# A change to a kernel

A Trainium2 kernel in raw Bass. Each change is traced through the code before it is run; then its result is given, and at the end why.

## The inputs

From the reference program:

~~~python
kernel_name = 'mk_gnn_preln_d2_gnn_r64_2a3422'
~~~

The reference program's inputs, by name, type and shape:

~~~text
x: float32 [100000, 128]
src: int32 [50000]
dst: int32 [50000]
edge_weight: float32 [50000]
L0_gnn_Ws: float32 [3, 128, 128]
L0_gnn_att_src: float32 [3, 128]
L0_gnn_att_dst: float32 [3, 128]
L0_gnn_bias: float32 [3, 128]
L1_gnn_We0: float32 [256, 128]
L1_gnn_be0: float32 [128]
L1_gnn_Wn0: float32 [256, 128]
L1_gnn_bn0: float32 [128]
L1_gnn_We1: float32 [384, 128]
L1_gnn_be1: float32 [128]
L1_gnn_Wn1: float32 [256, 128]
L1_gnn_bn1: float32 [128]
L1_gnn_We2: float32 [384, 128]
L1_gnn_be2: float32 [128]
L1_gnn_Wn2: float32 [256, 128]
L1_gnn_bn2: float32 [128]
~~~

## The kernel

This version passes the check below. Parts that the changes do not touch are left out, as marked.

~~~python
import numpy as np
import concourse.bass as bass
from concourse import mybir
from contextlib import ExitStack
N = 100000
E = 50000
C = 128
P = 128
U = 4
GE = -(-E // (P * U))
EP = GE * P * U
NB = GE * U * 2
# ... lines 13 to 30 left out
SG = 7
# ... lines 32 to 34 left out
ER, ED = 18, 14
assert W % MW == 0 and C % MW == 0 and WM * (N + 1) < 1 << 24 and MAPP * MAPN == N and TP * TU == TAIL and BP * BJ == NB and BP <= P and (NM - 1) * P * MU + LP * MU == N and LP <= P and GE % SG == 0 and all(sum(n) == GE and min(n) >= 4 for n in SIZES) and sum(NORM_SIZES) == GE
LAYERS = 3
# ... lines 38 to 44 left out
UE = 6
# ... lines 46 to 87 left out
def after(eng, sem, g, back=1):
    if g.i is not None or g.c >= back:
        eng.wait_ge(sem, g.count(1 - back))
def after_dma(eng, sem, g, each=16, since=0):
    if g.i is not None or g.c - since >= g.un:
        eng.wait_ge(sem, g.uses(0, each, since))
def after_dma_of(eng, sems, g, back, each=16, since=0):
    if g.i is not None or g.c - since >= back:
        old = g.before(back)
        eng.wait_ge(sems[old.slot], old.uses(1, each, since))
# ... lines 98 to 110 left out
def build(nc, x, edges, edge_w, dst_rows, src_lookups, bnd_rows, bnd_cols, bnd_numbers, slot_numbers, node_numbers,
# ... lines 112 to 115 left out
    V, S, T, Q = nc.vector, nc.scalar, nc.tensor, nc.gpsimd
# ... lines 117 to 132 left out
    dots = dram("dots", [2, EP])
# ... lines 134 to 139 left out
    with ExitStack() as ctx:
        def sb(name, shape, dt=f32, c=None):
            return (c or ctx).enter_context(nc.sbuf_tensor(name, shape, dt))
        settled = {}
        in_phase = []
        def sem(name):
            in_phase.append(nc.alloc_semaphore(name=name))
            return in_phase[-1]
# ... lines 148 to 152 left out
        def settle(eng):
            if eng.engine not in settled:
                settled[eng.engine] = nc.alloc_semaphore(name=f"settled_{len(settled)}")
            eng.sem_inc(settled[eng.engine], 1)
        def sems(name, n=4):
            return [sem(f"{name}{k}") for k in range(n)]
        banks = [ctx.enter_context(nc.psum_tensor(f"bank{k}", [P, U, P], f32)) for k in range(8)]
        flat_banks = [b[:, :, :].rearrange("p u e -> p (u e)") for b in banks]
# ... lines 161 to 164 left out
        ident = sb("ident", [P, P])
# ... lines 166 to 171 left out
        v_own = sb("v_own", [C, LAYERS, 2])
# ... lines 173 to 179 left out
        s_el = sem("edges_loaded")
# ... lines 181 to 186 left out
        with ExitStack() as c1:
# ... lines 188 to 204 left out
            before = sb("before", [GE, 1], f32, c1)
# ... lines 206 to 234 left out
            with nc.Block() as block:
# ... lines 236 to 354 left out
                def _(pe):
# ... lines 356 to 373 left out
                    T.transpose(banks[4][0:1, 1, 0:GE], all_kept[:, U * P - 1:U * P], ident[0:GE, 0:GE]).then_inc(s_tr, 1)
                    pe.wait_ge(s_dv, mark["opened"])
                    T.transpose(banks[5][0:GE, 0, 0:1], open_first[:, 0:GE], ident[0:1, 0:1]).then_inc(s_tr, 1)
# ... lines 377 to 396 left out
                def _(sp):
                    sp.dma_start(first_numbers[:, :], node_numbers).then_inc(s_nl, 16)
                    sp.dma_start(ident[:, :], eye).then_inc(s_ey, 16)
# ... lines 400 to 423 left out
        def norm_sems(name):
            return {k: sem(f"{name}_{k}") for k in ("stats", "moments", "var", "root", "rstd", "shift", "done")}
# ... lines 426 to 428 left out
        def norm_vector_a(v, z, t, rows, n, p, u):
            for k in range(u):
                last = V.bn_stats(t["st"][0:p, k, :], rows[0:p, k, :])
            last.then_inc(z["stats"], 1)
            v.wait_ge(z["stats"], n)
# ... lines 434 to 439 left out
        def norm_scalar_a(a, z, t, n, p, u):
            a.wait_ge(z["var"], n)
            S.activation(t["sc"][0:p, 1, 0:u], t["sc"][0:p, 0, 0:u], ACT.Sqrt).then_inc(z["root"], 1)
# ... lines 443 to 456 left out
        x_ld = sems("x_loaded", MR)
        norm_step, shifted, done1, done2 = (sem(k) for k in ("norm_step", "norm_shifted", "nodes_normed", "mid_nodes_normed"))
        h_st, g_st, r_st = sems("h_stored", 2), sems("h2_stored", 2), [sems(f"rows_stored{m}_", 2) for m in range(5)]
        d_t0, d_c0, c_t0, c_c0 = (sem(k) for k in ("d_transposed", "d_copied", "c_transposed", "c_copied"))
        d_mm, d_sg, d_ad, d_tr, d_rw = (sems(f"d_{k}", 3) for k in ("product", "gate", "added", "back", "rows"))
        c_mm, c_re, c_tr, c_rw = (sems(f"c_{k}", 3) for k in ("product", "relu", "back", "rows"))
        p_gx, p_rs = (sems(f"p_{k}", UX) for k in ("gathered", "rows_stored"))
        slots_set, p_mp = sem("node_slots_set"), sem("p_mapped")
        with ExitStack() as c2:
# ... lines 466 to 497 left out
            with nc.Block() as block:
                @block.sync
                def _(sp):
                    def load(g):
# ... lines 502 to 506 left out
                    def store(to, of, ready, landed, first=0):
                        def fn(g):
                            sp.wait_ge(ready, g.count())
# ... lines 510 to 561 left out
                def _(pe):
                    def enter(bank, of, ready, copied, made):
                        def fn(g):
                            p = parts(g)
                            pe.wait_ge(ready, g.count())
# ... lines 567 to 612 left out
                def _(a):
                    with nc.allow_non_contiguous_dma("slots of every node, beside its row"):
                        a.dma_start(tables[0][:, C:W], node_slots).then_inc(slots_set, 16)
                    def apply(k_, done, rows, to, landed, entered):
                        def fn(g):
                            p, t = parts(g), scales_of(g, k_)
                            a.wait_ge(shifted, g.c // MG + k_ * LN_LAG // MG + 1)
# ... lines 620 to 629 left out
                    def enter(bank, to, made, copied, used, back):
                        def fn(g):
# ... lines 632 to 634 left out
                            S.activation(to[g][:, :, 0:p], bank[:, :, 0:p], ACT.Copy).then_inc(copied, 1)
# ... lines 636 to 661 left out
                def _(v):
# ... lines 663 to 668 left out
                    def stats(k_, rows, loaded):
# ... lines 670 to 683 left out
                    def scales(g):
# ... lines 685 to 706 left out
                    def newton(g):
# ... lines 708 to 716 left out
                    def shifts(g):
# ... lines 718 to 720 left out
                        V.scalar_tensor_tensor(out=s[3], in0=s[3], scalar=-0.5, in1=s[2], op0=ALU.mult, op1=ALU.mult)\
                         .then_inc(shifted, 1)
# ... lines 723 to 730 left out
                    def stored(g, landed):
                        if g.i is not None or g.c >= 2:
                            v.wait_ge(landed[g.c % 2], g.value(g.c // 2 * 16, UN // 2 * 16))
                    def rows_of(m):
                        def fn(g):
                            p = parts(g)
                            v.wait_ge(d_tr[m], g.count())
                            if m < 2:
                                stored(g, r_st[m])
# ... lines 740 to 745 left out
                    def zrows_of(m):
                        def fn(g):
                            p = parts(g)
                            v.wait_ge(c_tr[m], g.count())
                            stored(g, r_st[2 + m])
# ... lines 751 to 756 left out
                    unrolled(v, GT, [(LAG_P[m] + 1, add(m)) for m in range(3)]
                             + [(1, newton), (0, stats(0, xm, x_ld))]
                             + [(LAG_B[0], rows_of(0)), (1, newton), (LAG_B[1], rows_of(1)), (LAG_B[2], rows_of(2))]
                             + [(16, stats(1, mid, None)), (LAG_ZB[0], zrows_of(0)), (1, newton), (LAG_ZB[1], zrows_of(1)),
                                (1, shifts), (LAG_ZB[2], zrows_of(2)), (0, scales)], UN, (scales, newton, shifts))
# ... lines 762 to 764 left out
        def flat(groups, work):
            work = [([g + lag for g in range(groups)] if isinstance(lag, int) else lag, fn) for lag, fn in work]
            for s in range(1 + max(steps[-1] for steps, _ in work)):
                for steps, fn in work:
                    for g in range(groups):
                        if steps[g] == s:
                            fn(g)
        def ready(eng, sem, n):
            if n > 0:
                eng.wait_ge(sem, n)
        def of_ring(name, n, shape=(P, U, P), dt=f32, c=None):
            return [sb(f"{name}{k}", list(shape), dt, c) for k in range(n)]
        def group_rows(t, g):
            return t[g * P * U:(g + 1) * P * U, :].rearrange("(p u) c -> p u c", p=P)
        def landed(eng, sem, g, each=16):
            eng.wait_ge(sem[g % len(sem)], (g // len(sem) + 1) * each)
        def left(eng, sem, g, each=16):
            if g >= len(sem):
                landed(eng, sem, g - len(sem), each)
        def all_landed(eng, sem, groups, each=16):
            for g in range(max(0, groups - len(sem)), groups):
                landed(eng, sem, g, each)
# ... lines 787 to 814 stand in the diff
                            n_norm[0] += 1
                            ins.then_inc(norm_step, 1)
                        def norm_seen():
                            v.wait_ge(norm_step, n_norm[0])
                        def tiles_of(g):
                            s = g // SG
                            return st[s % 2], [ms[s % 2][:, k, :] for k in range(4)]
                        def stats(g):
                            landed(v, ld, g)
                            for u in range(U):
                                norm(V.bn_stats(st[g // SG % 2][:, g % SG * U + u, :], rows[g % ER][:, u, :]))
                        def scales(g):
                            if g not in ends:
                                return
                            t, (a_, b_, y_, f_) = tiles_of(g)
                            ready(v, done, SG * (g // SG - 1))
# ... lines 831 to 844 left out
                        def newton(g):
                            if g not in ends:
# ... lines 847 to 852 left out
                            norm(V.scalar_tensor_tensor(out=y_, in0=a_, scalar=1.5, in1=y_, op0=ALU.add, op1=ALU.mult))
                            norm_seen()
                        def shifts(g):
                            if g not in ends:
                                return
# ... lines 858 to 868 stand in the diff
                            m, i = ms[g // SG % 2], g % SG * U
                            if g % SG == 0:
# ... lines 871 to 877 stand in the diff
                        def copy(g):
                            a.wait_ge(turned, g + 1)
                            ready(a, dotted, g - 1)
                            S.activation(hT[g % 2][:, :], flat_banks[g % 2], ACT.Copy).then_inc(copied, 1)
                        flat(GE, [(ED, apply), (ED + 1, copy)])
                    @block.tensor
# ... lines 884 to 899 stand in the diff
                            for u in range(U):
                                t = g * U + u
                                ready(q, done, t * (GE - 8) // (FIRST * U))
                                q.indirect_dma_start(
# ... lines 904 to 907 left out
        def gat_pass(l, rows_before, gathered_before):
# ... lines 909 to 913 left out
            ends = [b - 1 for b in begins[1:]]
# ... lines 915 to 923 left out
            scale_at = step_behind(lambda g: ends[block_of[g]] + 10)
            def later(n):
                return [s + n for s in scale_at]
            normal_at = step_behind(lambda g: scale_at[norm_ends[norm_of[g]]] + 9)
            XR, OR = FIRST if l == 0 else SB + 13, 9
            G0 = len(rows_before)
# ... lines 930 to 935 stand in the diff
                                                               ("raw_loaded", XQ)))
            sl, dl = sems(f"g{l}_scalars_loaded", 2), sems(f"g{l}_dots_stored", 2)
            decay_st = sems(f"g{l}_decays_stored", 3)
            pre_ld, pre_v, pre_p, pre_st, far_ld = (sem(f"g{l}_{k}") for k in (
# ... lines 940 to 945 stand in the diff
            rl, ns = sem(f"g{l}_last_marks_loaded"), sems(f"g{l}_norm_rows_stored", 3)
            norm_step, normed = sem(f"g{l}_norm_step"), sem(f"g{l}_normed")
            n_pre, n_seg, n_norm = [0], [0], [0]
            marks = {}
            with ExitStack() as c2:
                xs, xo = rows_before or of_ring(f"g{l}_xs", XR, c=c2), of_ring(f"g{l}_xo", OR, c=c2)
                gb = of_ring(f"g{l}_gb", 4, (P, U * P), c=c2)
                xw, acc = of_ring(f"g{l}_xw", 3, c=c2), of_ring(f"g{l}_acc", 3, (C, U * P), c=c2)
                so = of_ring(f"g{l}_so", 2, (P, UA, P), c=c2) if UA else None
                th, xn = of_ring(f"g{l}_th", 2, c=c2) if last_layer else None, of_ring(f"g{l}_xn", XN, c=c2)
                xh = None if last_layer else of_ring(f"g{l}_xh", 3, c=c2)
                xr = of_ring(f"g{l}_xr", XQ, c=c2) if last_layer else None
                half_ident = sb(f"g{l}_half_ident", [P, P], f32, c2) if last_layer else None
                if last_layer:
                    hn = of_ring(f"g{l}_hn", 3, c=c2)
                    marked = sb(f"g{l}_marked", [P, NT], f32, c2)
# ... lines 962 to 968 stand in the diff
                    return sizes[s] * U
                def tiles(s):
                    return slice(begins[s] * U, begins[s + 1] * U)
                zz = of_ring(f"g{l}_zz", 2, (P, ST), c=c2)
                sc, ee = of_ring(f"g{l}_sc", 2, (ST, 2, P), c=c2), of_ring(f"g{l}_ee", 2, (ST, 3, P), c=c2)
                ev, ex = of_ring(f"g{l}_ev", 2, (ST, 3, P), c=c2), of_ring(f"g{l}_ex", 2, (ST, 3, P), c=c2)
                mx, ls = of_ring(f"g{l}_mx", 2, (ST, P + 1), c=c2), of_ring(f"g{l}_ls", 2, (ST, P + 1), c=c2)
                t0, t1, pr, inv, gm = (of_ring(f"g{l}_{k}", 2, (ST, P), c=c2) for k in ("t0", "t1", "pr", "inv", "gm"))
                mc, lc = sb(f"g{l}_mc", [1, NT + 1], f32, c2), sb(f"g{l}_lc", [1, NT + 1], f32, c2)
                pc = of_ring(f"g{l}_pc", 2, (1, ST), c=c2)
                cols = of_ring(f"g{l}_cols", 3, (P, 2, ST), c=c2)
# ... lines 980 to 989 left out
                with nc.Block() as block:
                    @block.vector
                    def _(v):
# ... lines 993 to 1001 left out
                        if last_layer:
                            pre(V.tensor_scalar(half_ident[:, :], ident[:, :], 0.5, None, ALU.mult))
# ... lines 1004 to 1089 left out
                        def sum_carry(g):
                            if g not in ends:
# ... lines 1092 to 1100 left out
                        def shares(g):
                            if g not in ends:
# ... lines 1103 to 1122 left out
                        def columns(g):
                            if g not in ends:
# ... lines 1125 to 1127 left out
                            ready(v, scaled, begins[max(0, s - 2)])
                            ready(v, selfed, begins[max(0, s - 2)])
                            step(V.tensor_copy(cols[s % 3][:, :, 0:rows(s)], banks[7][:, 0:2, 0:rows(s)]))
                            marks["columns", s] = n_seg[0]
                        def source_dots(g):
                            landed(v, gx, g, 16 * U)
                            s = block_of[g]
                            ready(v, pb, 6 * (s - 2) + 1)
                            ready(v, sdot, g)
                            if l == 0:
                                V.tensor_copy(look[:, g * U:(g + 1) * U, :], xs[g % XR][:, :, C:C + MW]).then_inc(looked, 1)
                            for u in range(U):
                                i = (g - begins[s]) * U + u
                                last = V.tensor_tensor_reduce(out=junk[:, u, :], in0=xs[g % XR][:, u, 0:C], in1=v_src[:, l, :],
                                                              scale=1.0, scalar=0.0, op0=ALU.mult, op1=ALU.add,
                                                              accum_out=zz[s % 2][:, i:i + 1])
                            last.then_inc(sdot, 1)
# ... lines 1145 to 1155 stand in the diff
                        def sum_edges(g):
                            v.wait_ge(turned, g + 1)
                            landed(v, gl, g)
                            ready(v, product, g - 2)
                            ready(v, summed, g)
                            V.tensor_tensor_scan(acc[g % 3][:, :], gb[g % 4][:, :], flat_banks[g % 2],
                                                 acc[(g - 1) % 3][:, U * P - 1:U * P] if g else 0.0, ALU.mult, ALU.add)\
                             .then_inc(summed, 1)
                        def new_rows(g):
                            v.wait_ge(tanh, g + 1)
                            v.wait_ge(half, g + 1)
                            left(v, rl_, g)
                            ready(v, back, g - 3)
# ... lines 1169 to 1175 left out
                        def stats(g):
# ... lines 1177 to 1180 left out
                        def scales(g):
# ... lines 1182 to 1185 left out
                            t, (a_, b_, y_, f_) = st[s % 2][:, 0:n, :], (ms[s % 2][:, k, 0:n] for k in range(4))
                            mask = marked[:, norm_begins[s] * U:norm_begins[s + 1] * U]
                            v.wait_ge(rl, 16)
                            ready(v, normed, norm_begins[max(0, s - 1)])
# ... lines 1190 to 1214 left out
                        flat(GE, ([] if last_layer else [(later(6), new_rows)])
                             + [(6, logits), (7, arguments), (8, sum_carry), (9, columns), (5, source_dots), (later(1), add_self),
                                  (6, max_carry), (7, sums), (8, shares), (later(3), sum_edges)]
                             + ([(later(8), stats), (later(8), scales)] if last_layer else []))
                    @block.sync
                    def _(sp):
                        def load_own_scalars(g):
                            if g == 0:
                                for k in range(2):
                                    sp.dma_start(own_s[:, k, :], dots[k:k + 1, :].rearrange("a (g e) -> (a g) e", g=GE))\
# ... lines 1225 to 1235 left out
                        def load_scalars(g):
# ... lines 1237 to 1240 left out
                            ready(sp, ab, s - 1)
# ... lines 1242 to 1244 left out
                        def store_decays(g):
                            if g not in ends:
# ... lines 1247 to 1250 left out
                        def load_decays(g):
                            landed(sp, decay_st, block_of[g])
                            ready(sp, summed, g - 3)
                            sp.dma_start(gb[g % 4][:, :], decays[g * U:(g + 1) * U, :].rearrange("(a u) e -> a (u e)", a=1)
                                         .broadcast_to([P, U * P])).then_inc(gl[g % 4], 16)
                        def load_own(g):
                            ready(sp, new, g - OR + 1)
                            sp.dma_start(xo[g % OR][:, :, :], group_rows(own_of(l), g)).then_inc(ol[g % OR], 16)
                        def load_raw(g):
                            ready(sp, joined, g - XQ + 1)
                            sp.dma_start(xr[g % XQ][:, :, :], group_rows(raw_rows, g)).then_inc(xl[g % XQ], 16)
                        def store_rows(g):
# ... lines 1263 to 1265 left out
                              .then_inc(rl_[g % 4], 16)
                        def load_marks(g):
                            if g == 0:
                                sp.dma_start(marked[:, :], last_marks).then_inc(rl, 16)
                        def store_normed(g):
# ... lines 1271 to 1288 stand in the diff
                            if g < G0:
                                return
                            ready(q, scaled, g - XR + 1)
                            if l == 0:
                                ready(q, looked, g - XR + 1)
# ... lines 1294 to 1302 left out
                        flat(GE, [(0, gather)])
                    @block.tensor
                    def _(pe):
                        pe.wait_ge(pre_v, marks["scanned"])
                        T.transpose(banks[6][0:1, 0, 0:GE], own_d[:, 0:1], ident[0:GE, 0:GE])
                        T.transpose(banks[6][0:1, 1, 0:GE], kept_all[:, 0:1], ident[0:GE, 0:GE]).then_inc(pre_p, 1)
                        pe.wait_ge(pre_v, marks["row"])
                        T.transpose(banks[7][0:GE, 0, 0:1], pre_row[:, 2, 1:GE + 1], ident[0:1, 0:1]).then_inc(pre_p, 1)
                        pe.wait_ge(pre_v, marks["own"])
                        def dots_to_rows(g):
                            if g not in ends:
# ... lines 1314 to 1318 left out
                            T.transpose(banks[6][0:rows(s), 0, :], zz[s % 2][:, 0:rows(s)], ident[:, :]).then_inc(pb, 1)
                        def max_to_row(g):
                            if g not in ends:
# ... lines 1322 to 1325 left out
                            T.transpose(banks[6][0:1, 1, 0:n], mx[k][0:n, P:P + 1], ident[0:n, 0:n]).then_inc(pb, 1)
                        def max_to_column(g):
                            if g not in ends:
# ... lines 1329 to 1331 left out
                            T.transpose(banks[6][0:rows(s), 2, 0:1], mc[:, tiles(s)], ident[0:1, 0:1]).then_inc(pb, 1)
                        def sums_to_row(g):
                            if g not in ends:
# ... lines 1335 to 1338 left out
                            T.transpose(banks[6][0:1, 3, 0:n], ls[k][0:n, P:P + 1], ident[0:n, 0:n])
                            T.transpose(banks[6][0:1, 3, 64:64 + n], pr[k][0:n, P - 1:P], ident[0:n, 0:n]).then_inc(pb, 1)
                        def sums_to_column(g):
                            if g not in ends:
# ... lines 1343 to 1345 left out
                            T.transpose(banks[6][0:rows(s), 2, 64:65], lc[:, tiles(s)], ident[0:1, 0:1]).then_inc(pb, 1)
                        def to_columns(g):
                            if g not in ends:
# ... lines 1349 to 1354 left out
                            T.transpose(banks[7][:, 0, 0:n], ex[k][0:n, 1, :], ident[0:n, 0:n])
                            T.transpose(banks[7][:, 1, 0:n], ex[k][0:n, 2, :], ident[0:n, 0:n]).then_inc(pb, 1)
                        def turn(g):
                            pe.wait_ge(selfed, g + 1)
                            ready(pe, summed, g - 1)
                            for u in range(U):
                                last = T.transpose(banks[g % 2][:, u, :], xw[g % 3][:, u, :], ident[:, :])
                            last.then_inc(turned, 1)
                        def multiply(g):
                            to = banks[2 + g % 2]
                            pe.wait_ge(summed, g + 1)
                            if last_layer:
                                ready(pe, tanh, g - 1)
                            else:
                                ready(pe, new, g - 1)
# ... lines 1370 to 1375 left out
                        def join_rows(g):
# ... lines 1377 to 1379 left out
                            ready(pe, new, g - 1)
                            to = flat_banks[4 + g % 2]
                            T.matmul(to, lhsT=ident[:, :], rhs=xo[g % OR][:, :, :].rearrange("p u c -> p (u c)"),
                                     start=True, stop=False)
                            T.matmul(to, lhsT=ident[:, :], rhs=xr[g % XQ][:, :, :].rearrange("p u c -> p (u c)"),
# ... lines 1385 to 1387 left out
                        def turn_back(g):
                            pe.wait_ge(new, g + 1)
                            ready(pe, copied, g)
                            for u in range(U):
# ... lines 1392 to 1402 stand in the diff
                    def _(a):
                        def scale(g):
                            if g in begins:
                                a.wait_ge(vb, marks["columns", block_of[g]])
# ... lines 1407 to 1416 stand in the diff
                        def add_half(g):
                            landed(a, ol, g)
                            ready(a, new, g - 2)
                            S.activation(xh[g % 3][:, :, :], xo[g % OR][:, :, :], ACT.Copy, bias=0.5).then_inc(half, 1)
                        def join(g):
                            a.wait_ge(joined, g + 1)
                            ready(a, normed, g - XN + 1)
                            if g >= XN:
                                landed(a, rl_, g - XN)
                            S.activation(xn[g % XN][:, :, :], banks[4 + g % 2][:, :, :], ACT.Copy, bias=0.5).then_inc(new, 1)
                        def gate(g):
                            a.wait_ge(product, g + 1)
                            if last_layer:
                                ready(a, joined, g - 1)
                            S.activation(th[g % 2][:, :, :] if last_layer else banks[2 + g % 2][:, :, :],
                                         banks[2 + g % 2][:, :, :], ACT.Tanh, scale=0.5).then_inc(tanh, 1)
                        def weights(g):
                            if g not in ends:
# ... lines 1435 to 1440 left out
                            n = rows(s)
                            S.activation(ex[k][0:n, :, :], ev[k][0:n, :, :], ACT.Exp).then_inc(ab, 1)
                        def copy_back(g):
                            a.wait_ge(back, g + 1)
# ... lines 1445 to 1453 stand in the diff
                                a.wait_ge(norm_step, marks["scales", s])
                            left(a, ns, g)
                            for u in range(U):
                                i = (g - norm_begins[s]) * U + u
# ... lines 1458 to 1466 stand in the diff
            up = l == 1
            last_layer = l == LAYERS - 1
            slot_word = FIRSTS if up else LASTS
            ld, gx, ef, me = (sems(f"n{l}_{k}", UE) for k in ("loaded", "gathered", "feats_loaded", "mid_loaded"))
            nl_ = sems(f"n{l}_norms_loaded", UE)
            rw = sem(f"n{l}_out_rows_loaded")
            fs, rs, sc = (sems(f"n{l}_{k}", UE) for k in ("feats_stored", "rows_stored", "scattered"))
# ... lines 1474 to 1492 left out
            with ExitStack() as c2:
# ... lines 1494 to 1512 left out
                def flat_of(k, g):
                    return flat_banks[k + g.c % 2]
                def norm_of(g):
                    return flat_banks[4 + g.c % NR]
                def edges_of(g):
                    return flat_of(2, g) if last_layer else flat_banks[2 + g.c % 3]
                def messages_of(g):
                    return norm_of(g) if last_layer else edges_of(g)
                with nc.Block() as block:
                    @block.sync
                    def _(sp):
# ... lines 1524 to 1526 left out
                        def load(g):
# ... lines 1528 to 1533 left out
                            sp.dma_start(xd[g][:, :, :], slots_of(tables[L], g)).then_inc(ld[b], 16)
                            if last_layer:
                                sp.dma_start(n3[g][:, :], norm_rows[ds(group(g), 1), :, :].rearrange("a k e -> (a k) e"))\
                                  .then_inc(ld[b], 16)
                            sp.dma_start(km[g][:, :], keep_rows[:, ds(first_edge(g) + (0 if up else 1), P * U)]
                                         .broadcast_to([P, P * U])).then_inc(ld[b], 16)
                            if not last_layer:
                                sp.dma_start(m7[g][3:3 + U, :], not_owner[:, ds(first_edge(g) + (1 if up else 0), P * U)]
                                             .rearrange("a (u e) -> (a u) e", u=U)).then_inc(ld[b], 16)
# ... lines 1543 to 1561 left out
                        def store_rows(g):
# ... lines 1563 to 1597 left out
                    def _(pe):
                        def enter(g):
                            b = g.slot
                            pe.wait_ge(ld[b], g.uses(1, per_load))
# ... lines 1602 to 1623 left out
                        def weights(g):
# ... lines 1625 to 1665 left out
                    def _(a):
                        def copy_src(g):
                            a.wait_ge(src_t, g.count())
                            after(a, edge, g, 3)
                            S.activation(sT[g][:, :], flat_banks[0], ACT.Copy).then_inc(src_c, 1)
# ... lines 1671 to 1680 left out
                        def relu_rows(g):
                            after_dma_of(a, rs, g, 3)
                            a.wait_ge(node, g.count())
                            S.activation(xn[g][:, :, :], bank_of(6, g)[:, :, :], ACT.Relu).then_inc(rows, 1)
# ... lines 1685 to 1690 left out
                        def last_rows(g):
                            after_dma_of(a, sc, g, UE, 16 * U)
                            a.wait_ge(back, g.count())
                            S.activation(xn[g][:, :, :], banks[7][:, :, :], ACT.Copy).then_inc(rows, 1)
# ... lines 1695 to 1762 left out
    first, last = tiles[:, 0], tiles[:, -1]
    before = np.concatenate([np.full(1, -1, dst.dtype), last[:-1]])
# ... lines 1765 to 1809 left out
~~~

## The check

Each version is built for the chip and then run in the instruction-level simulator with its race detector on. The run must end, and the outputs must be finite and agree with the reference within bounds. A version can fail by a data race, a semaphore race, a deadlock, NaN or inf, wrong values, a read of memory that it has not written, or a refusal by the build. The simulator fills memory that was never written with NaN and refuses most reads of bytes that still belong to an earlier tile.

## Change 1, to the kernel above

~~~diff
--- before.py
+++ after.py
@@ -787,28 +787,38 @@
         def edges_pass(first_rows, first_gathered):
             ld, stored, ds_ = sems("edges_loaded", ER), sems("own_rows_stored", 8), sems("dots_stored", 4)
             norm_step, shifted, done = (sem(f"edges_norm_{k}") for k in ("step", "shifted", "done"))
-            turned, copied, dotted, out_ready = (sem(f"edges_{k}") for k in ("turned", "copied", "dotted", "dots_copied"))
+            turned, copied, dotted, cols_out, cols_turned, out_ready = (sem(f"edges_{k}") for k in (
+                "turned", "copied", "dotted", "dot_columns_copied", "dot_columns_turned", "dots_copied"))
+            affine, done_v = sem("edges_affine"), sem("edges_last_tile_done")
+            DB = 2 * SG * U
             ends, n_norm = [(s + 1) * SG - 1 for s in range(GE // SG)], [0]
             with ExitStack() as c2:
                 st, ms = of_ring("en_st", 2, (P, SG * U, 6), c=c2), of_ring("en_ms", 2, (P, 4, SG * U), c=c2)
                 rows, h = of_ring("en_rows", ER, c=c2), of_ring("en_h", 8, c=c2)
                 hT = of_ring("en_hT", 2, (C, U * P), c=c2)
-                dt = of_ring("en_dots", 4, (2, U * P), c=c2)
+                dc, dt = of_ring("en_dot_columns", 2, (P, DB), c=c2), of_ring("en_dots", 2, (DB, P), c=c2)
                 with nc.Block() as block:
                     @block.sync
                     def _(sp):
                         def load(g):
                             ready(sp, done, g - ER + 1)
+                            ready(sp, done_v, g - ER + 1)
                             sp.dma_start(rows[g % ER][:, :, :], group_rows(raw_rows, g)).then_inc(ld[g % ER], 16)
                         def store(g):
                             sp.wait_ge(done, g + 1)
+                            sp.wait_ge(done_v, g + 1)
                             sp.dma_start(group_rows(own0, g), h[g % 8][:, :, :]).then_inc(stored[g % 8], 16)
                         def store_dots(g):
-                            sp.wait_ge(out_ready, g + 1)
-                            sp.dma_start(dots[:, g * P * U:(g + 1) * P * U], dt[g % 4][:, :]).then_inc(ds_[g % 4], 16)
-                        flat(GE, [(0, load), (ED + 1, store), (ED + 5, store_dots)])
+                            if g not in ends:
+                                return
+                            b = g // SG
+                            sp.wait_ge(out_ready, b + 1)
+                            for k in range(2):
+                                sp.dma_start(dots[k, b * SG * U * P:(b + 1) * SG * U * P].rearrange("(t e) -> t e", e=P),
+                                             dt[b % 2][k * SG * U:(k + 1) * SG * U, :]).then_inc(ds_[b % 2], 16)
+                        flat(GE, [(0, load), (ED + 1, store), (ED + 6, store_dots)])
                         all_landed(sp, stored, GE)
-                        all_landed(sp, ds_, GE)
+                        all_landed(sp, ds_, GE // SG, 32)
                     @block.vector
                     def _(v):
                         def norm(ins):
@@ -858,11 +868,33 @@
                             _, (a_, b_, y_, f_) = tiles_of(g)
                             V.scalar_tensor_tensor(out=f_, in0=f_, scalar=-0.5, in1=y_, op0=ALU.mult, op1=ALU.mult)\
                              .then_inc(shifted, 1)
+                        def last_tile(g):
+                            m, i = ms[g // SG % 2], g % SG * U + U - 1
+                            v.wait_ge(shifted, g // SG + 1)
+                            left(v, stored, g)
+                            ready(v, turned, g - 7)
+                            V.tensor_scalar(h[g % 8][:, U - 1, :], rows[g % ER][:, U - 1, :], m[:, 2, i:i + 1],
+                                            m[:, 3, i:i + 1], ALU.mult, ALU.add).then_inc(affine, 1)
+                        def last_relu(g):
+                            v.wait_ge(affine, g + 1)
+                            V.tensor_scalar(h[g % 8][:, U - 1, :], h[g % 8][:, U - 1, :], 0.0, None, ALU.max).then_inc(done_v, 1)
+                        def copy_columns(g):
+                            if g not in ends:
+                                return
+                            b = g // SG
+                            v.wait_ge(dotted, g + 1)
+                            ready(v, cols_turned, b - 1)
+                            V.tensor_copy(dc[b % 2][:, :].rearrange("p (k t) -> p k t", k=2),
+                                          flat_banks[2 + b % 2][:, 0:DB].rearrange("p (t k) -> p k t", k=2)).then_inc(cols_out, 1)
                         def copy_dots(g):
-                            v.wait_ge(dotted, g + 1)
-                            left(v, ds_, g)
-                            V.tensor_copy(dt[g % 4][:, :], flat_banks[2 + g % 4][0:2, :]).then_inc(out_ready, 1)
-                        flat(GE, [(4, newton), (5, newton), (6, newton), (6, shifts), (ED + 4, copy_dots), (3, stats), (3, scales)])
+                            if g not in ends:
+                                return
+                            b = g // SG
+                            v.wait_ge(cols_turned, b + 1)
+                            left(v, ds_, b, 32)
+                            V.tensor_copy(dt[b % 2][:, :], flat_banks[4 + b % 2][0:DB, 0:P]).then_inc(out_ready, 1)
+                        flat(GE, [(ED, last_tile), (4, newton), (5, newton), (6, newton), (6, shifts), (ED + 4, copy_columns),
+                                  (ED + 5, copy_dots), (ED, last_relu), (3, stats), (3, scales)])
                     @block.scalar
                     def _(a):
                         def apply(g):
@@ -871,7 +903,7 @@
                                 a.wait_ge(shifted, g // SG + 1)
                             left(a, stored, g)
                             ready(a, turned, g - 7)
-                            for u in range(U):
+                            for u in range(U - 1):
                                 last = S.activation(h[g % 8][:, u, :], rows[g % ER][:, u, :], ACT.Relu,
                                                     bias=m[:, 3, i + u:i + u + 1], scale=m[:, 2, i + u:i + u + 1])
                             last.then_inc(done, 1)
@@ -884,16 +916,27 @@
                     def _(pe):
                         def turn(g):
                             pe.wait_ge(done, g + 1)
+                            pe.wait_ge(done_v, g + 1)
                             ready(pe, copied, g - 1)
                             for u in range(U):
                                 last = T.transpose(banks[g % 2][:, u, :], h[g % 8][:, u, :], ident[:, :])
                             last.then_inc(turned, 1)
                         def dot(g):
+                            b, i = g // SG, g % SG * U
                             pe.wait_ge(copied, g + 1)
-                            ready(pe, out_ready, g - 3)
-                            T.matmul(flat_banks[2 + g % 4][0:2, :], lhsT=v_own[:, 0, :], rhs=hT[g % 2][:, :],
-                                     start=True, stop=True).then_inc(dotted, 1)
-                        flat(GE, [(ED, turn), (ED + 2, dot)])
+                            ready(pe, cols_out, b - 1)
+                            for u in range(U):
+                                last = T.matmul(flat_banks[2 + b % 2][:, 2 * (i + u):2 * (i + u) + 2],
+                                                lhsT=hT[g % 2][:, u * P:(u + 1) * P], rhs=v_own[:, 0, :], start=True, stop=True)
+                            last.then_inc(dotted, 1)
+                        def turn_dots(g):
+                            if g not in ends:
+                                return
+                            b = g // SG
+                            pe.wait_ge(cols_out, b + 1)
+                            ready(pe, out_ready, b - 1)
+                            T.transpose(flat_banks[4 + b % 2][0:DB, 0:P], dc[b % 2][:, :], ident[:, :]).then_inc(cols_turned, 1)
+                        flat(GE, [(ED + 5, turn_dots), (ED, turn), (ED + 2, dot)])
                     @block.gpsimd
                     def _(q):
                         for g in range(FIRST):
@@ -930,6 +973,9 @@
             XN = SG + 5 if last_layer else 4
             XQ = 6
             UA = 0 if l == 1 else 2
+            UA_END = GE - 18
+            def by_scalar(g):
+                return UA if g < UA_END else 0
             gx = gathered_before or sems(f"g{l}_gathered", XR)
             looked = sem(f"g{l}_lookups_kept")
             ol, gl, rl_, xl = (sems(f"g{l}_{k}", n) for k, n in (("own_loaded", OR), ("decay_loaded", 4), ("rows_stored", 4),
@@ -940,6 +986,8 @@
                 "own_scalars_loaded", "own_scalar_step", "own_scalars_turned", "own_scalars_stored",
                 "tile_fars_loaded"))
             vb, pb, ab = (sem(f"g{l}_{k}") for k in ("softmax_step", "softmax_turned", "softmax_weights"))
+            cols_out, cols_turned = sem(f"g{l}_dot_columns_copied"), sem(f"g{l}_dot_columns_turned")
+            DG, DB = SG, 2 * SG * U
             sdot, scaled, selfed, turned, summed, product, tanh, half, new, joined, back, copied, dotted, dots_out = (
                 sem(f"g{l}_{k}") for k in ("source_dots", "scaled", "self_added", "turned", "summed", "product", "tanh", "half",
                                            "new_rows", "rows_joined", "turned_back", "copied", "dotted", "dots_copied"))
@@ -962,7 +1010,8 @@
                     st = of_ring(f"g{l}_st", 2, (P, SG * U, 6), c=c2)
                     ms = of_ring(f"g{l}_ms", 2, (P, 4, SG * U), c=c2)
                 nT = None if last_layer else of_ring(f"g{l}_nT", 2, (C, U * P), c=c2)
-                dt = None if last_layer else of_ring(f"g{l}_dt", 2, (2, U * P), c=c2)
+                dc = None if last_layer else sb(f"g{l}_dot_columns", [P, DB], f32, c2)
+                dt = None if last_layer else of_ring(f"g{l}_dt", 2, (DB, P), c=c2)
                 junk = sb(f"g{l}_junk", [P, U, P], f32, c2)
                 ST = SB * U
                 def rows(s):
@@ -1145,11 +1194,11 @@
                         def add_self(g):
                             v.wait_ge(scaled, g + 1)
                             landed(v, ol, g)
-                            for u in range(U - UA):
+                            for u in range(U - by_scalar(g)):
                                 last = V.scalar_tensor_tensor(out=xw[g % 3][:, u, :], in0=xo[g % OR][:, u, :],
                                                               scalar=column(g, 1, u), in1=xw[g % 3][:, u, :],
                                                               op0=ALU.mult, op1=ALU.add)
-                            if UA:
+                            if by_scalar(g):
                                 last = V.tensor_tensor(xw[g % 3][:, U - UA:U, :], xw[g % 3][:, U - UA:U, :], so[g % 2][:, :, :],
                                                        ALU.add)
                             last.then_inc(selfed, 1)
@@ -1271,18 +1320,23 @@
                             sp.wait_ge(normed, g + 1)
                             sp.dma_start(group_rows(tables[LAYERS], g), hn[g % 3][:, :, :]).then_inc(ns[g % 3], 16)
                         def store_dots(g):
-                            sp.wait_ge(dots_out, g + 1)
-                            sp.dma_start(dots[:, g * P * U:(g + 1) * P * U], dt[g % 2][:, :]).then_inc(dl[g % 2], 16)
+                            if g % DG < DG - 1:
+                                return
+                            b = g // DG
+                            sp.wait_ge(dots_out, b + 1)
+                            for k in range(2):
+                                sp.dma_start(dots[k, b * DG * U * P:(b + 1) * DG * U * P].rearrange("(t e) -> t e", e=P),
+                                             dt[b % 2][k * DG * U:(k + 1) * DG * U, :]).then_inc(dl[b % 2], 16)
                         flat(GE, [(0, load_own_scalars), (6, store_own_scalars), (7, load_scalars),
                                   (9, store_decays), (later(1), load_decays), (later(-2), load_own)]
                              + ([(later(1), load_raw), (later(4), load_marks), (later(8), store_rows),
                                  ([n + 1 for n in normal_at], store_normed)] if last_layer
-                                else [(later(7), store_rows), (later(9), store_dots)]))
+                                else [(later(7), store_rows), (later(10), store_dots)]))
                         all_landed(sp, rl_, GE)
                         if last_layer:
                             all_landed(sp, ns, GE)
                         else:
-                            all_landed(sp, dl, GE)
+                            all_landed(sp, dl, GE // DG, 32)
                     @block.gpsimd
                     def _(q):
                         def gather(g):
@@ -1392,11 +1446,19 @@
                                 last = T.transpose(banks[4][:, u, :], xn[g % XN][:, u, :], ident[:, :])
                             last.then_inc(back, 1)
                         def dot(g):
+                            i = g % DG * U
                             pe.wait_ge(copied, g + 1)
-                            ready(pe, dots_out, g)
-                            T.matmul(flat_banks[5][0:2, :], lhsT=v_own[:, l + 1, :], rhs=nT[g % 2][:, :],
-                                     start=True, stop=True).then_inc(dotted, 1)
-                        flat(GE, [(6, max_to_row), (8, sums_to_column), (later(2), turn), (later(4), multiply)]
+                            ready(pe, dots_out, g // DG)
+                            for u in range(U):
+                                last = T.matmul(flat_banks[5][:, 2 * (i + u):2 * (i + u) + 2], lhsT=nT[g % 2][:, u * P:(u + 1) * P],
+                                                rhs=v_own[:, l + 1, :], start=True, stop=True)
+                            last.then_inc(dotted, 1)
+                        def turn_dots(g):
+                            if g % DG < DG - 1:
+                                return
+                            pe.wait_ge(cols_out, g // DG + 1)
+                            T.transpose(flat_banks[5][0:DB, P:2 * P], dc[:, :], ident[:, :]).then_inc(cols_turned, 1)
+                        flat(GE, ([] if last_layer else [(later(9), turn_dots)]) + [(6, max_to_row), (8, sums_to_column), (later(2), turn), (later(4), multiply)]
                              + [(5, dots_to_rows), (6, max_to_column), (7, sums_to_row), (8, to_columns)]
                              + ([(later(6), join_rows)] if last_layer else [(later(7), turn_back), (later(8), dot)]))
                     @block.scalar
@@ -1407,10 +1469,10 @@
                             ready(a, turned, g - 2)
                             for u in range(U):
                                 last = S.activation(xw[g % 3][:, u, :], xs[g % XR][:, u, 0:C], ACT.Copy, scale=column(g, 0, u))
-                            if UA:
+                            if by_scalar(g):
                                 landed(a, ol, g)
                                 ready(a, selfed, g - 1)
-                            for u in range(U - UA, U):
+                            for u in range(U - by_scalar(g), U):
                                 last = S.activation(so[g % 2][:, u - U + UA, :], xo[g % OR][:, u, :], ACT.Copy,
                                                     scale=column(g, 1, u))
                             last.then_inc(scaled, 1)
@@ -1445,9 +1507,18 @@
                             ready(a, dotted, g - 1)
                             S.activation(nT[g % 2][:, :], flat_banks[4], ACT.Copy).then_inc(copied, 1)
                         def copy_dots(g):
+                            if g % DG < DG - 1:
+                                return
+                            b = g // DG
+                            a.wait_ge(cols_turned, b + 1)
+                            left(a, dl, b, 32)
+                            S.activation(dt[b % 2][:, :], flat_banks[5][0:DB, P:2 * P], ACT.Copy).then_inc(dots_out, 1)
+                        def copy_columns(g):
+                            if g % DG < DG - 1:
+                                return
                             a.wait_ge(dotted, g + 1)
-                            left(a, dl, g)
-                            S.activation(dt[g % 2][:, :], flat_banks[5][0:2, :], ACT.Copy).then_inc(dots_out, 1)
+                            S.activation(dc[:, :].rearrange("p (k t) -> p k t", k=2),
+                                         flat_banks[5][:, 0:DB].rearrange("p (t k) -> p k t", k=2), ACT.Copy).then_inc(cols_out, 1)
                         def normalise(g):
                             s = norm_of[g]
                             if g in norm_begins:
@@ -1458,9 +1529,9 @@
                                 last = S.activation(hn[g % 3][:, u, :], xn[g % XN][:, u, :], ACT.Relu,
                                                     bias=ms[s % 2][:, 3, i:i + 1], scale=ms[s % 2][:, 2, i:i + 1])
                             last.then_inc(normed, 1)
-                        flat(GE, [(7, weights), (scale_at, scale)] + ([(later(7), join)] if last_layer else [(later(4), add_half)])
+                        flat(GE, [(7, weights), (scale_at, scale)] + ([] if last_layer else [(later(9), copy_dots)]) + ([(later(7), join)] if last_layer else [(later(4), add_half)])
                              + [(later(5), gate)]
-                             + ([(normal_at, normalise)] if last_layer else [(later(7), copy_back), (later(8), copy_dots)]))
+                             + ([(normal_at, normalise)] if last_layer else [(later(7), copy_back), (later(8), copy_columns)]))
             end_phase()
         def net_pass(l):
             L = LAYERS + l
~~~

### Trace

1. Hunks in order.
   - `edges_pass` semaphores: adds `cols_out`, `cols_turned`, `affine`, `done_v` and `DB = 2*SG*U` = 56. The line `ds_ = sems("dots_stored", 4)` stays.
   - Rings: `dt` goes from 4 × (2, 512) to 2 × (56, 128); new `dc` is 2 × (128, 56).
   - sync: `load` and `store` also wait on `done_v`. `store_dots` runs once per 7 groups with two DMAs on `ds_[b % 2]`. The tail is `all_landed(sp, ds_, GE // SG, 32)`.
   - vector: `last_tile`, `last_relu`, `copy_columns`, block `copy_dots`.
   - scalar: `apply` covers 3 tiles instead of 4.
   - tensor: `turn` waits on `done_v`; `dot` writes columns in banks 2+b%2; `turn_dots` writes banks 4+b%2.
   - `gat_pass`: `by_scalar`, `UA_END = 80`, `cols_out`, `cols_turned`, one `dc`, `dt` 2 × (56, 128), store by blocks on `dl` (2 semaphores), dot and transpose both in bank 5, scalar copies.

2. Counts. GE = ceil(50000/512) = 98, SG = 7, so there are 14 blocks, b = 0..13. ER = 18, ED = 14.

3. Rings and `done_v`. Can the load overwrite rows that vector still reads? `last_tile` reads `rows[g % ER][:, 3, :]`, and the load of g waits for `done_v` >= g-17, which is the completion of group g-18. `last_relu` waits `affine >= g + 1` before its in-place ReLU, so the same-engine read after write is closed by a semaphore. `h` slot 3 is rewritten after `left(v, stored, g)` and `turned >= g-7`, so g-8 is both stored and transposed.

4. Scale columns. Vector's `last_tile` for block s runs at steps 7s+14..7s+20. `shifts` of that block runs at 7s+12, before it. `scales` of block s+2, the next user of `ms[s%2]`, is at 7s+23, and `affine` has been waited for by then. Scalar's reads are held by `ready(v, done, SG*(g//SG-1))`. No early overwrite remains.

5. Layout. The matmul puts out[p, k] for tile t = (g%7)*4+u at column 2t+k. The copy moves it to dc column k*28+t, and the transpose makes it row k*28+t. The store writes `dots[k, b*3584 + t*128 + e]`, which is g*512 + u*128 + e, the same place as before. The dot has lhsT [128,128], rhs [128,2] and output [128,2]: legal fp32 shapes inside one bank. Each matmul is a complete group, so clearing the bank's written bits loses no sum; the Trainium skill's PSUM page says `first_mm` clears bits and not data.

6. Edge-pass PSUM reuse. Bank 2+b%2: `dot` waits `cols_out >= b-1`, so block b-2 is copied. Bank 4+b%2: `turn_dots` waits `out_ready >= b-1`. `dc[b%2]`: the copy waits `cols_turned >= b-1`. All three have the right distance for rings of two.

7. `dt` in the edge pass. Who frees `dt[b % 2]`? The helper is `left`: `if g >= len(sem): landed(eng, sem, g - len(sem), each)`. Here `len(ds_)` is 4, while slots and increments use b % 2.
   - b = 0: vector writes `dt[0]`; sync issues two DMAs that read it, each adding 16 to `ds_[0]`.
   - b = 1: the same with `dt[1]` and `ds_[1]`.
   - b = 2: `left(v, ds_, 2, 32)` tests 2 >= 4 and waits for nothing, then `V.tensor_copy(dt[0]...)` overwrites the source of block 0's DMAs.

8. Does another wait close b = 2? Before the write vector waits `cols_turned >= 3`, `dotted`, `done`, `turned`, `ld` and `stored`. None is incremented by the `dots` DMAs, and sync waits on `ds_` only in the tail. Later row loads on the same queue are waited for by vector, but the Trainium skill's DMA page says completion is not FIFO per issuing engine, so those give no order to the earlier DMA's read. The write-after-read pair on `dt[0]` is therefore unordered: a data race, first at b = 2 and again at b = 3 on `dt[1]`.

9. Follow the same mismatch on. At b = 4 the wait is `ds_[0] >= 32`. Block 0 gives 32 and block 2 gives another 32, and nothing orders these increments, so either block's DMAs can fill the count. At b = 6 the wait is `ds_[2] >= 32`, and `ds_[2]` is never incremented since `store_dots` uses only indices 0 and 1. Vector would stop there for ever. The tail would too: `all_landed` with 14 groups waits `ds_[2] >= 96` for g = 10.

10. `gat_pass` dots. `dl` has 2 semaphores, `dt` has 2 slots, and `left(a, dl, b, 32)` waits on block b-2 with value (b//2)*32; it matches. Bank 5: `copy_columns` waits for the block's last `dotted`; `turn_dots` waits `cols_out >= b+1`; `copy_dots` waits `cols_turned >= b+1`; the next block's `dot` waits `dots_out >= b+1`. PE and scalar alternate on the bank. The single `dc` is rewritten only after scalar has waited for `cols_turned`. `turn_dots` at `later(9)` is listed first, ahead of a `dot` of g+1 at the same step. `step_behind` is left out, so strict spacing is not shown.

11. `by_scalar`. For g = 79 it is UA, for g = 80 it is 0. Then vector adds all four tiles, scalar's range U..U is empty, and `last` comes from the scaling loop. `xo` is waited for by `landed(v, ol, g)` in `add_self`. SBUF shrinks: in the edge pass 4 × 2048 bytes become 2 × 512 + 2 × 224 per partition.

12. Weighing. One stale constant, four `ds_` semaphores over a ring of two, gives an unordered overwrite of `dt[0]` at block 2, an ambiguous wait at block 4 and an unsatisfiable wait at block 6. The hang is certain if the run gets that far. The race is present on every schedule in the sense of missing order and comes four blocks earlier, so with the race detector on, the data race is expected to be reported first. A hang is the close alternative, should the detector order DMAs of one queue or report only at the end.

Verdict before the run: it fails with a data race (chance of passing: 2 in 100).

### Result

The version failed with a semaphore race.

~~~text
SemaphoreRace: DVE (I-40942) waits for semaphore $158 dots_stored0 >= 32, which can be met by SP (I-39692) (incremented it to 16), SP (I-39693) (incremented it to 32) and also by SP (I-39782) (incremented it to 48), SP (I-39783) (incremented it to 64): on hardware the wait may pass after either.
~~~

## Trying a fix

Step 9 found this wait: `left(v, ds_, 4, 32)` is DVE's `dots_stored0 >= 32`, which SP's block 0 increments (to 16, 32) and block 2 increments (to 48, 64) can both meet. `sems("dots_stored", 4)` must match the two `dt` slots and `ds_[b % 2]`.

~~~diff
--- before.py
+++ after.py
@@ -786,5 +786,5 @@
                 landed(eng, sem, g, each)
         def edges_pass(first_rows, first_gathered):
-            ld, stored, ds_ = sems("edges_loaded", ER), sems("own_rows_stored", 8), sems("dots_stored", 4)
+            ld, stored, ds_ = sems("edges_loaded", ER), sems("own_rows_stored", 8), sems("dots_stored", 2)
             norm_step, shifted, done = (sem(f"edges_norm_{k}") for k in ("step", "shifted", "done"))
             turned, copied, dotted, cols_out, cols_turned, out_ready = (sem(f"edges_{k}") for k in (
~~~

With two semaphores, block 2 waits for `ds_[0] >= 32` and block 4 for 64, so each overwrite of `dt` follows both DMAs of the slot's last block, and no later increment can stand in. The tail asks 7 × 32 = 224 of each, which 14 blocks supply. No space is added. The remaining risk is a fault in `gat_pass`, which the first stop may have hidden; its printed waits on bank 5, `dc` and `dl` match their rings. Chance of passing: 90 in 100.

The patched version passed the check.

The pass confirms that two semaphores over the two `dt` slots clear the reported wait, and no second fault appeared behind it, in `gat_pass` or elsewhere; the patched version was not run on a chip. The patch cures the fault and gives up no part of the change. Vector already had to reuse `dt` every second block, and `dl` in `gat_pass` already had two semaphores, so no other place needs mending.

## Why change 1 failed

A wait for at least a count of DMA increments is safe only if every increment that it does not count is ordered after the wait or after the increments that it counts; this is the race detector's rule. Before the change `dt`, the increments and `ds_` all went by `g % 4`, so vector's `left` wait came before the next store on the same semaphore was let go. The change made vector skip that wait at block 2.

On a chip the wait for 32 does not by itself show which block's DMAs have ended, and the Trainium skill's DMA page wants one semaphore per in-flight slot. The row loads that vector waits for protect the data here, but at block 6 a chip would hang on `ds_[2]` (not run).

The trace in hindsight. Step 12 went wrong in its ranking. Step 9 had already derived the reported fault: "nothing orders these increments, so either block's DMAs can fill the count". Step 12 put the write of `dt[0]` at block 2 first and left the semaphore race out of the comparison of outcomes.

That overwrite is in fact ordered, so step 8's conclusion does not follow. By the flat steps, block 0's dots are stored at step 26, and vector writes block 2 at step 39, after waiting in `stats` for group 35, loaded at step 35 on the same queue. Completion is not FIFO per issuing engine, but within one queue of one DMA engine a later packet's write comes after an earlier packet's read. A 128-partition load uses all 16 engines, so its full count covers every engine that read `dt[0]`. Step 12 named this possibility, "should the detector order DMAs of one queue", but expected only a hang from it.

The other counts hold: 32 at block 4, `ds_[2]` at block 6 and 96 in the tail. In the patched version the waits at blocks 4 and 6 are for `ds_[0]` at 64 and 96, and the tail waits for 224 on each semaphore.

To carry over. When a change shortens a buffer ring or moves its increments to `b % n`, check that the semaphore list has the same length wherever the wait helper divides by `len(sem)`, and work out the wait value and its possible increments for each early reuse. In ranking the outcomes, weigh an ambiguous wait as its own fault beside the overwrite and the hang, and before calling an overwrite unordered, look for a later DMA of the same queue, on every engine that the earlier one used, that the writer waits for.
